# A change to a kernel

A Trainium2 kernel in raw Bass. Each change is traced through the code before it is run; then its result is given, and at the end why.

## The inputs

From the reference program:

~~~python
kernel_name = 'mk_conv_seq_d4_conv_nchw128_r2_a26876'
~~~

The reference program's inputs, by name, type and shape:

~~~text
x: float32 [4, 64, 32, 32]
L0_conv_w1: float32 [64, 64]
L0_conv_b1: float32 [64]
L0_conv_w2: float32 [64, 64]
L0_conv_b2: float32 [64]
L0_conv_w3: float32 [64, 64]
L0_conv_b3: float32 [64]
L0_conv_wd1: float32 [64, 64]
L0_conv_bd1: float32 [64]
L0_conv_wd2: float32 [64, 64]
L0_conv_bd2: float32 [64]
L0_conv_alpha: float32 []
L1_conv_w1: float32 [64, 64, 3, 3]
L1_conv_alpha1: float32 [1]
L1_conv_gamma1: float32 [64]
L1_conv_beta1: float32 [64]
L1_conv_w2: float32 [64, 64, 3, 3]
L1_conv_alpha2: float32 [1]
L1_conv_gamma2: float32 [64]
L1_conv_beta2: float32 [64]
L2_conv_w1: float32 [64, 64, 3, 3]
L2_conv_w2: float32 [64, 64, 3, 3]
L2_conv_gamma1: float32 [64]
L2_conv_beta1: float32 [64]
L2_conv_mean1: float32 [64]
L2_conv_var1: float32 [64]
L2_conv_gamma2: float32 [64]
L2_conv_beta2: float32 [64]
L2_conv_mean2: float32 [64]
L2_conv_var2: float32 [64]
L3_conv_w1: float32 [16, 64]
L3_conv_g1: float32 [16]
L3_conv_b1: float32 [16]
L3_conv_x_min: float32 [16, 4]
L3_conv_x_max: float32 [16, 4]
L3_conv_y_min: float32 [16, 4]
L3_conv_y_max: float32 [16, 4]
L3_conv_g2: float32 [64]
L3_conv_b2: float32 [64]
~~~

## The kernel

This version passes the check below. Parts that the changes do not touch are left out, as marked.

~~~python
from contextlib import ExitStack
import concourse.bass as bass
from concourse import mybir
F32 = mybir.dt.float32
BF16 = mybir.dt.bfloat16
F32R = mybir.dt.float32r
ALU = mybir.AluOpType
ACT = mybir.ActivationFunctionType
AX = mybir.AxisListType
NB, C, H, W = 4, 64, 32, 32
S2 = W // 2
HW = H * W
HALF = H * S2
JT = HW // 128
PITCH = S2 + 1
PAD = 1 + (H + 2) * PITCH + 1
OC, BOX = 16, 4
EPS = 1e-5
MAGIC = 12582912.0
QN, QP = -4.0, 3.0
LEVELS = 15.0
PIECES = 8
LSQ_G = float((C * C * 9 * QP) ** -0.5)
# ... lines 24 to 26 left out
P_COLS = 326
K_ID, K_SWAP, K_SUM8, K_AVGQ, K_IR, K_IR1, K_JW, K_JW1, K_MASK, K_PART, K_EPS = (
    0, 128, 256, 384, 512, 544, 576, 608, 640, 644, 652)
K_MAGIC = 653
K_COLS = 654
HEAD = 6
WA_COLS = 640 + HEAD
NA, NBW = 384, 192
WARM = 7
RELU_DVE = (15,)
SUM_POOL = (0, 1, 2, 3)
D_AFTER = 3
H_BANK, HT_BANK, AVG_BANK = 6, 4, 5
HT_BANKS = (4, 5)
F_BANKS = (6, 6, 4, 4, 5, 2, 0, 7)
F_AVG_BANK = 1
BANKS = ((6, 4, 5, 0), (7, 1, 2, 3))
def c_after(b):
    return 5
def b_after(b):
    return 1 if b == 0 else 0
def attention_uses():
    uses = [("C", 0), ("B", 0)]
    for b in range(NB):
        for t in range(JT):
            uses.append(("S", b * JT + t))
            if b == 0 and t == 1:
                uses.append(("D", 0))
            if b + 1 < NB and t in (b_after(b), c_after(b), D_AFTER):
                uses.append(({b_after(b): "B", c_after(b): "C", D_AFTER: "D"}[t], b + 1))
    return uses
def build(nc, x, wa, wconv, par, cst, out):
    uses = attention_uses()
    by_act, by_dve = [], []
    for n, (kind, _) in enumerate(uses):
        by_act.append((by_act[-1] if by_act else 0) + (kind != "D"))
        by_dve.append((by_dve[-1] if by_dve else 0) + (kind == "D"))
    act_after = {u: by_act[n] for n, u in enumerate(uses)}
    slot_of = {u: n % 3 for n, u in enumerate(uses)}
    with ExitStack() as ctx:
        def sb(name, shape, dt=F32):
            return ctx.enter_context(nc.sbuf_tensor(name, [128] + shape, dt))
        def sem(name):
            return ctx.enter_context(nc.semaphore(name))
        def sems(name, n):
            return [sem(f"{name}{i}") for i in range(n)]
        parm = sb("parm", [P_COLS])
        consts = sb("consts", [K_COLS])
        ident_bf = sb("ident_bf", [128], BF16)
        wq = sb("wq", [4, 6, 128], F32R)
        img = sb("img", [2, NB, PAD], F32R)
        spin = sb("spin", [512], BF16)
        y1 = sb("y1", [NB, HALF])
        box_t = sb("box_t", [3, C * H])
        rows_w = sb("rows_w", [OC, BOX * H])
        wraw = sb("wraw", [4, NA + NBW])
        wtmp = sb("wtmp", [2, NA + NBW])
        w1f = sb("w1f", [OC])
        w1p = sb("w1p", [3, OC], BF16)
        wp = sb("wp", [3, 2 * OC], BF16)
        nb2 = sb("nb2", [1])
        bd = sb("bd", [1])
# ... lines 89 to 117 left out
        def sa(name, shape, dt=F32):
            return att.enter_context(nc.sbuf_tensor(name, [128] + shape, dt))
# ... lines 120 to 140 left out
        x15 = sb("x15", [NB, HALF])
        q_in = sb("q_in", [2, HALF], BF16)
        xi = sb("xi", [NB, HALF], BF16)
        hs = sb("hs", [HALF])
# ... lines 145 to 147 left out
        ps = ctx.enter_context(nc.psum_tensor("ps", [128, 8, 512], F32))
        def slot(u):
            n = slot_of[u]
            return ps[:, 2 * n:2 * n + 2, :].rearrange("q a n -> q (a n)")
        y_of = (y1, y2, y3)
        def block_copy(q, half, copy):
            rows, m = slice(32 * q, 32 * q + 32), 32 * q + 16 * half
            return copy(hblk[rows, :, m:m + 16],
                        ps[rows, HT_BANKS[half], 256 * half:256 * half + 256].rearrange("q (m o) -> q o m", o=OC))
        def image(part, b, kh=1, ds=0, q=slice(0, 128)):
            first = 1 + PITCH * kh + ds
            return img[q, part, b, first:first + H * PITCH].rearrange("q (r s) -> q r s", s=PITCH)[:, :, 0:S2]
        def head(p):
            return wbc[:, 256 + p:257 + p]
        def as_rows(t):
            return t.rearrange("q (r s) -> q r s", s=S2)
        x_in = sems("x_in", NB)
        par_in, wa_in, cst_in, wconv_in = (sem(n) for n in ("par_in", "wa_in", "cst_in", "wconv_in"))
        w_sum, w_fold, w_val, biases = (sem(n) for n in ("w_sum", "w_fold", "w_val", "biases"))
        warm_zero, b_first = sem("warm_zero"), sem("b_first")
        wdd_in, edge_sum, edge_clip = sem("wdd_in"), sem("edge_sum"), sem("edge_clip")
        act_step, d_done = sem("act_step"), sem("d_done")
        bc_ready, d_ready, s_ready = sem("bc_ready"), sem("d_ready"), sem("s_ready")
        max_ready, rz_ready, dz_ready, pv_done = sem("max_ready"), sem("rz_ready"), sem("dz_ready"), sem("pv_done")
        gen = sems("gen", 3)
        hi_done, lo_done, sides_done = sem("hi_done"), sem("lo_done"), sem("sides_done")
        conv_done = sems("conv_done", 4)
        wq_ready = sems("wq_ready", 4)
        wq_zero, borders_zero, hblk_zero = (sem(n) for n in ("wq_zero", "borders_zero", "hblk_zero"))
        tanh_done, wmax_part, wmax_done = sem("tanh_done"), sem("wmax_part"), sem("wmax_done")
        rows_ready, cols_ready, cols_placed = sem("rows_ready"), sem("cols_ready"), sem("cols_placed")
        wp_ready, id_ready = sem("wp_ready"), sem("id_ready")
        ev_var, ev_sqrt, ev_ready = sem("ev_var"), sem("ev_sqrt"), sem("ev_ready")
        bn_stat, bn_own, bn_other, bn_var, bn_sqrt, bn_ready = (sems(n, 2) for n in (
            "bn_stat", "bn_own", "bn_other", "bn_var", "bn_sqrt", "bn_ready"))
        sum_ready = sem("sum_ready")
        q_relu, q_int, q_ready = sem("q_relu"), sem("q_int"), sem("q_ready")
        x15_ready, xi_ready, xi_up = sem("x15_ready"), sem("xi_ready"), sem("xi_up")
        h_raw, h_stat, h_all, h_var, h_sqrt, h_ab, h_ready = (sem(n) for n in (
            "h_raw", "h_stat", "h_all", "h_var", "h_sqrt", "h_ab", "h_ready"))
        tr_ready, hblk_act, hblk_dve = sem("tr_ready"), sem("hblk_act"), sem("hblk_dve")
        t_ready, ts_act, f_ready = sem("t_ready"), sem("ts_act"), sem("f_ready")
        xt_ready, xf_ready = sem("xt_ready"), sem("xf_ready")
        f_stat, f_avg, f_dev_done, f_sqr, f_vavg, f_var, f_sqrt, f_bias, f_scale, f_add = (sem(n) for n in (
            "f_stat", "f_avg", "f_dev_done", "f_sqr", "f_vavg", "f_var", "f_sqrt", "f_bias", "f_scale", "f_add"))
        f_lin, f_sum, f_out, f_out_pool = sem("f_lin"), sem("f_sum"), sem("f_out"), sem("f_out_pool")
        chain = sem("dve_chain")
        pchain = sem("pool_chain")
        stored, f_out_dve = sem("stored"), sem("f_out_dve")
        warm = spin[:]
        block = ctx.enter_context(nc.Block())
        @block.sync
        def _(sp):
            sp.dma_start(xd[:, 0, :], x[:, 0:HALF]).then_inc(x_in[0], 16)
            sp.wait_ge(wa_in, 16)
            sp.dma_start(wdd[:], wa[:, 256 + HEAD:WA_COLS]).then_inc(wdd_in, 16)
            sp.dma_start(parm[:], par).then_inc(par_in, 16)
            sp.dma_start(xd[:, 1, :], x[:, HALF:2 * HALF]).then_inc(x_in[1], 16)
            sp.dma_start(consts[:], cst).then_inc(cst_in, 16)
            for b in range(2, NB):
                sp.dma_start(xd[:, b, :], x[:, b * HALF:(b + 1) * HALF]).then_inc(x_in[b], 16)
            sp.dma_start(wraw[:].rearrange("q k n -> q (k n)"), wconv).then_inc(wconv_in, 16)
            for g in range(4):
                done = range(4 * (g + 1))
                by_dve = sum(o in RELU_DVE for o in done)
                by_pool = sum(o in SUM_POOL for o in done)
                sp.wait_ge(f_out_pool, by_pool)
                if len(done) > by_dve + by_pool:
                    sp.wait_ge(f_out, len(done) - by_dve - by_pool)
                if by_dve:
                    sp.wait_ge(f_out_dve, by_dve)
                sp.dma_start(out[:, 512 * g:512 * (g + 1)],
                             fo[:, 4 * g:4 * g + 4, :].rearrange("q o n -> q (o n)")).then_inc(stored, 16)
            sp.wait_ge(stored, 64)
        @block.tensor
        def _(pe):
            mm = nc.tensor.matmul
            pe.wait_ge(warm_zero, 1)
            def keep_warm(n):
                for _ in range(n):
                    mm(ps[:, 6, :], warm[:, 0:128], warm, start=True, stop=True)
            keep_warm(WARM)
            def wait_slot(n):
                if n >= 3:
                    if uses[n - 3][0] == "D":
                        pe.wait_ge(d_done, by_dve[n - 3])
                    else:
                        pe.wait_ge(act_step, by_act[n - 3])
                        if n == 4:
                            pe.wait_ge(b_first, 2)
# ... lines 238 to 286 left out
            def values(g):
                b, t = divmod(g, JT)
                y = ps[:, 6 + b % 2, :]
                if g == 0:
                    mm(y, wds[:], xd[:, b, :], start=True, stop=False)
                pe.wait_ge(dz_ready, g + 1)
                for p in range(2):
                    last = mm(y[64 * p:64 * p + 64, :], dz[:, g % 4, :], probs[:, g % 3, 512 * p:512 * p + 512],
                              start=False, stop=t == JT - 1)
                last.then_inc(pv_done, 1)
            pe.wait_ge(wa_in, 16)
            for n, (kind, i) in enumerate(uses):
                if kind == "S":
                    scores(n, i)
                    if i == 1:
                        pe.wait_ge(w_sum, 2)
                        mm(ps[:, 7, 0:64], wdd[0:64, 0:128], wds[0:64, 0:64], start=True, stop=True)
                        mm(ps[:, 7, 64:128], b3b[0:64, :], wds[0:64, 0:64], start=True, stop=True).then_inc(w_fold, 1)
                    if i % 2 and i >= 3:
                        values(i - 3)
                        values(i - 2)
                else:
                    project(n, kind, i)
            def arrived(k, b, part):
                if k == 3:
                    pe.wait_ge(q_ready, b + 1)
                else:
                    pe.wait_ge((hi_done, lo_done)[part], NB * k + b + 1)
            def main_taps(k, b, part, begin=True, stop=False):
                arrived(k, b, part)
                for kh in range(3):
                    last = mm(ps[:, BANKS[k % 2][b], :], wq[:, k, kh, :], image(part, b, kh),
                              start=begin and part == kh == 0, stop=stop and kh == 2)
                if stop:
                    last.then_inc(conv_done[k], 1)
            def side_taps(k, even, odd, begin=False, stop=False, stops=None):
                n, down = (3, 0) if k < 2 else (2, 1)
                last = (1 if k < 3 else 0, n - 1)
                for part in range(last[0] + 1):
                    for a in range(n):
                        ends = stops or ((even, odd) if stop else ())
                        end = (part, a) == last
                        o = mm(ps[:, BANKS[k % 2][odd], :], wq[64:128, k, 3 + a, :],
                               image(part, odd, a + down, -1, slice(64, 128)),
                               start=begin and part == a == 0, stop=end and odd in ends)
                        e = mm(ps[:, BANKS[k % 2][even], :], wq[0:64, k, 3 + a, :],
                               image(part, even, a, 1, slice(0, 64)), start=False, stop=end and even in ends)
                for i, last_tap in ((odd, o), (even, e)):
                    last_tap.then_inc(conv_done[k] if i in ends else sides_done, 1)
            swaps = [0]
            def swap_images():
                swaps[0] += 2
                pe.wait_ge(sides_done, swaps[0])
            def swap_image():
                swaps[0] += 1
                pe.wait_ge(sides_done, swaps[0])
            def convolve(k, b, begin=True):
                main_taps(k, b, 0, begin)
                if k < 3:
                    main_taps(k, b, 1, begin)
            def finish(k):
                side_taps(k, 0, 1)
                arrived(k, 3, 0)
                arrived(k, 3, 1)
                side_taps(k, 2, 3, begin=True)
                swap_images()
                side_taps(k, 1, 0, stop=True)
                swap_images()
                side_taps(k, 3, 2, stops=(2,))
                swap_image()
                main_taps(k, 3, 0, begin=False)
                main_taps(k, 3, 1, begin=False, stop=True)
            def keep_busy(n, bank):
                for _ in range(n):
                    mm(ps[:, bank, :], ident_bf[:], spin[:], start=True, stop=True)
            def average(k):
                spare = BANKS[1 - k][3]
                keep_busy(4, spare)
                pe.wait_ge(bn_stat[k], NB)
                mm(ps[:, BANKS[1 - k][1], 0:6 * NB], consts[:, K_SWAP:K_SWAP + 128],
                   st[:, k].rearrange("q b n -> q (b n)"), start=True, stop=True).then_inc(bn_other[k], 1)
                keep_busy((8, 11)[k], spare)
            pe.wait_ge(wq_ready[0], 5)
            pe.wait_ge(borders_zero, 3)
            pe.wait_ge(id_ready, 1)
            pe.wait_ge(gen[0], NB - 1)
            main_taps(0, 0, 0)
            main_taps(0, 0, 1)
            values(NB * JT - 2)
            pe.wait_ge(act_step, act_after[("S", NB * JT - 3)])
            main_taps(0, 1, 0)
            main_taps(0, 1, 1)
            values(NB * JT - 1)
            convolve(0, 2)
            pe.wait_ge(act_step, act_after[("S", NB * JT - 2)])
            finish(0)
            average(0)
            pe.wait_ge(wq_ready[1], 5)
            for b in range(NB - 1):
                convolve(1, b)
            finish(1)
            average(1)
            pe.wait_ge(wq_ready[2], 7)
            for b in range(NB - 1):
                convolve(2, b)
            finish(2)
            pe.wait_ge(wq_ready[3], 7)
            convolve(3, 0)
            convolve(3, 1)
            side_taps(3, 0, 1)
            swap_images()
            side_taps(3, 1, 0, stop=True)
            convolve(3, 2)
            arrived(3, 3, 0)
            side_taps(3, 2, 3, begin=True)
            swap_images()
            side_taps(3, 3, 2, stops=(2,))
            swap_image()
            main_taps(3, 3, 0, begin=False, stop=True)
            pe.wait_ge(wp_ready, 1)
            pe.wait_ge(id_ready, 1)
            def residual(b, s):
                col = xi[:, b, :].rearrange("q (r s) -> q r s", s=S2)[:, :, s]
                pick = ident_bf[:].rearrange("q (p o x) -> q p o x", p=2, x=BOX)
                for x_ in range(BOX):
                    last = mm(ps[32 * x_:32 * x_ + 32, BANKS[1][b], 32 * s:32 * s + 32], col, pick[:, :, :, x_],
                              start=True, stop=True)
                return last
            def bottleneck(*images):
                pe.wait_ge(xi_ready, images[-1] + 1)
                for i in range(3):
                    for b in images:
                        last = mm(ps[32 * b:32 * b + 32, H_BANK, :], wp[:, i, :], xi[:, b, :],
                                  start=i == 0, stop=i == 2)
                return last
            def residuals(b, h):
                pe.wait_ge(xi_ready, b + 1)
                for s in range(8 * h, 8 * h + 8):
                    last = residual(b, s)
                last.then_inc(xt_ready, 1)
# ... lines 427 to 433 left out
            mm(ps[:, AVG_BANK, 0:48], consts[:, K_SUM8:K_SUM8 + 128], h_parts[:].rearrange("q i n -> q (i n)"),
               start=True, stop=True).then_inc(h_all, 1)
            residuals(1, 1)
            keep_busy(2, BANKS[0][3])
# ... lines 438 to 453 left out
            def box_rows(g):
                pe.wait_ge(xf_ready, g + 1)
                for o in range(4 * g, 4 * g + 4):
                    last = mm(ps[:, BANKS[1][g], 128 * (o % 4):128 * (o % 4) + 128], hblk[:, o, :], rows_w[:, o, :],
                              start=True, stop=True)
                last.then_inc(t_ready, 1)
            def box_columns(g):
                pe.wait_ge(ts_act, g + 1)
                for o in range(4 * g, 4 * g + 4):
                    for x_ in range(BOX):
                        last = mm(ps[32 * x_:32 * x_ + 32, F_BANKS[o // 2], 128 * (o % 4):128 * (o % 4) + 128],
                                  ts[:, o, 32 * x_:32 * x_ + 32],
                                  cols_blk[:, BOX * o + x_].rearrange("q b j -> q (b j)"), start=True, stop=True)
                    if o % 2:
                        last.then_inc(f_ready, 1)
            def final_means(h):
                pe.wait_ge(f_stat, h + 1)
                mm(ps[:, F_AVG_BANK, 0:48], consts[:, K_AVGQ:K_AVGQ + 128],
                   st2[:, 8 * h:8 * h + 8, :].rearrange("q o n -> q (o n)"), start=True, stop=True).then_inc(f_avg, 1)
            def final_variances(h):
                pe.wait_ge(f_sqr, h + 1)
                mm(ps[:, F_AVG_BANK, 64:80], consts[:, K_AVGQ:K_AVGQ + 128],
                   f_sq[:, 8 * h:8 * h + 8, :].rearrange("q o n -> q (o n)"), start=True, stop=False)
                mm(ps[:, F_AVG_BANK, 64:80], consts[:, K_AVGQ:K_AVGQ + 128],
                   st2[:, 8 * h:8 * h + 8, 2:6:3], start=False, stop=True).then_inc(f_vavg, 1)
            box_rows(0)
            box_rows(1)
# ... lines 481 to 491 left out
        def _(act):
            act.dma_start(wbc[:], wa[:, 0:256 + HEAD]).then_inc(wa_in, 16)
            def run(o, i, f, **kw):
                return nc.scalar.activation(o, i, f, **kw)
            def b_out(b):
                act.wait_ge(bc_ready, 2 * b + 1)
                run(b32[:, b % 2, :], slot(("B", b)), ACT.Identity, bias=head(P_B1)).then_inc(act_step, 1)
            def c_out(b):
                act.wait_ge(bc_ready, 2 * b + 2)
                run(c32[:, b % 2, :], slot(("C", b))[:, 0:HALF], ACT.Identity, bias=nb2[:], scale=-1.0)\
                    .then_inc(act_step, 1)
            def exponentials(g):
                act.wait_ge(max_ready, g + 1)
                if g >= 3:
                    act.wait_ge(pv_done, g - 2)
                run(probs[:, g % 3, :], slot(("S", g)), ACT.Exp, bias=nmax[:, g:g + 1], scale=-1.0,
                    accum_out=zsum[:, g:g + 1]).then_inc(act_step, 1)
            def image_out(k, b, src, func, **kw):
                run(image(0, b), as_rows(src), func, **kw).then_inc(hi_done, 1)
                run(y_of[k][:, b, :], src, func, **kw).then_inc(gen[k], 1)
            def block0_out(b):
                act.wait_ge(pv_done, JT * (b + 1))
                image_out(0, b, ps[:, 6 + b % 2, :], ACT.Identity, bias=bd[:])
# ... lines 515 to 555 left out
            def inner(b):
                act.wait_ge(conv_done[2], b + 1)
                act.wait_ge(gen[2], b + 1)
                run(tmp[:, b, :], ps[:, BANKS[0][b], :], ACT.Relu, bias=ev_bias[:, 0:1], scale=ev_scale[:, 0:1])\
                    .then_inc(q_relu, 1)
            def outer_out(b):
                act.wait_ge(sum_ready, b + 1)
                image_out(2, b, tmp[:, b, :], ACT.Relu, bias=bn_b[:, 1:2])
            def outer_clip(b):
                act.wait_ge(xi_up, b + 1)
                run(xi[:, b, :], tmpo[:, b, :], ACT.Relu, bias=consts[:, K_MAGIC:K_MAGIC + 1]).then_inc(xi_ready, 1)
# ... lines 567 to 572 left out
            def x_out(b):
                act.wait_ge(xt_ready, 2 * (b + 1))
                run(xf[:, :, 32 * b:32 * b + 32], ps[:, BANKS[1][b], :].rearrange("q (j o) -> q o j", o=OC), ACT.Copy,
                    scale=1.0 / LEVELS).then_inc(xf_ready, 1)
            def rows_out(g):
                act.wait_ge(t_ready, g + 1)
                run(ts[:, 4 * g:4 * g + 4, :].rearrange("q o n -> q (o n)"), ps[:, BANKS[1][g], :], ACT.Copy)\
                    .then_inc(ts_act, 1)
            act.wait_ge(rows_ready, PIECES)
            x_out(0)
            act.wait_ge(h_var, 1)
            run(h_std[:], hmv[:, 1:2], ACT.Sqrt, bias=consts[:, K_EPS:K_EPS + 1], scale=LEVELS ** -2).then_inc(h_sqrt, 1)
            act.wait_ge(h_ab, 2)
            for half in range(2):
# ... lines 587 to 591 left out
            for half in range(2):
                act.wait_ge(tr_ready, half + 1)
                for q in range(2):
                    block_copy(q, half, lambda o, i: run(o, i, ACT.Copy)).then_inc(hblk_act, 1)
            x_out(1)
            rows_out(0)
# ... lines 598 to 602 left out
            def final_sqrt(h):
                act.wait_ge(f_var, h + 1)
                run(f_std[:, 8 * h:8 * h + 8], f_v[:, 8 * h:8 * h + 8], ACT.Sqrt, bias=consts[:, K_EPS:K_EPS + 1],
                    scale=1.0 / 64).then_inc(f_sqrt, 1)
# ... lines 607 to 613 left out
            def final_relu(o):
                act.wait_ge(f_add, o + 1 - len(SUM_POOL))
                run(fo[:, o, :], fo[:, o, :], ACT.Relu, bias=f_b[:, o:o + 1]).then_inc(f_out, 1)
# ... lines 617 to 626 left out
        def _(dve):
            V = nc.vector
            links = [0]
            def link(ins):
                links[0] += 1
                ins.then_inc(chain, 1)
                dve.wait_ge(chain, links[0])
            V.memset(warm, 0.0).then_inc(warm_zero, 1)
            images = img[:].rearrange("q i b n -> q (i b) n").bitcast(F32)
            V.memset(images[:, :, 0:1 + PITCH], 0.0).then_inc(borders_zero, 1)
            V.memset(images[:, :, PAD - 1 - PITCH:PAD], 0.0).then_inc(borders_zero, 1)
            V.memset(images[:, :, 2 * PITCH:2 * PITCH + H * PITCH].rearrange("q i (r s) -> q i r s", s=PITCH)[:, :, :, 0], 0.0)\
                .then_inc(borders_zero, 1)
            dve.wait_ge(wa_in, 16)
            V.tensor_scalar(nb2[:], head(P_B2), -1.0, None, ALU.mult).then_inc(biases, 1)
            V.tensor_tensor(bd[:], head(P_BD1), head(P_BD2), ALU.add).then_inc(biases, 1)
            V.tensor_copy(b3b[:], head(P_B3).to_broadcast([128, 128])).then_inc(w_sum, 1)
            def first_half_of_b():
                dve.wait_ge(bc_ready, 2)
                for cols in (slice(0, 128), slice(128, HALF)):
                    V.tensor_scalar(b32[:, 0, cols], slot(("B", 0))[:, cols], head(P_B1), None, ALU.add)\
                        .then_inc(b_first, 1)
            def value_weights():
                dve.wait_ge(w_fold, 1)
                alpha = head(P_ALPHA)
                V.tensor_scalar(wval[:], ps[:, 7, 0:64], alpha, None, ALU.mult).then_inc(w_val, 1)
                link(V.tensor_scalar(brow[:], ps[:, 7, 64:128], alpha, None, ALU.mult))
            def d_out(b):
                dve.wait_ge(d_ready, b + 1)
                if b >= 2:
                    dve.wait_ge(dz_ready, JT * (b - 1))
                both = slot(("D", b)).rearrange("q (p n) -> q p n", p=2)[:, :, 0:256]
                V.tensor_tensor(d32[:, b % 2].rearrange("q (p t) c -> q p t c", p=2),
                                both.rearrange("q p (t c) -> q p t c", c=C),
                                brow[:].unsqueeze(1).unsqueeze(1).to_broadcast([128, 2, JT // 2, C]), ALU.add)\
                    .then_inc(d_done, 1)
            def normalise(g):
                b, t = divmod(g, JT)
                dve.wait_ge(act_step, act_after[("S", g)])
                V.reciprocal(rz[:, g:g + 1], zsum[:, g:g + 1]).then_inc(rz_ready, 1)
                dve.wait_ge(rz_ready, g + 1)
                if t == 0:
                    dve.wait_ge(d_done, b + 1)
                if g >= 4:
                    dve.wait_ge(pv_done, g - 3)
                V.tensor_scalar(dz[:, g % 4, :], d32[:, b % 2, t, :], rz[:, g:g + 1], None, ALU.mult)\
                    .then_inc(dz_ready, 1)
            def low_part(k, b):
                dve.wait_ge(hi_done, NB * k + b + 1)
                dve.wait_ge(gen[k], b + 1)
                V.tensor_tensor(image(1, b), as_rows(y_of[k][:, b, :]), image(0, b).bitcast(F32), ALU.subtract)\
                    .then_inc(lo_done, 1)
            def place_b(k, src, nbw):
                for half in range(2):
                    q = slice(64 * half, 64 * half + 64)
                    o = slice(64 * (1 - half), 64 * (1 - half) + 64)
                    yield wq[q, k, 3:3 + nbw, o], src[q, NA:NA + 64 * nbw].rearrange("q (a n) -> q a n", n=64)
            def lsq_parts():
                dve.wait_ge(par_in, 16)
                la = parm[:, P_LA:P_LA + 2]
                link(V.tensor_scalar(lsq_t[:], la, LSQ_G, None, ALU.mult))
                link(V.tensor_tensor(lsq[:], la, lsq_t[:], ALU.subtract))
            def lsq_scale():
                link(V.tensor_tensor(lsq[:], lsq_t[:], lsq[:], ALU.add))
                link(V.reciprocal(lsq_r[:], lsq[:]))
            def lsq_gains():
                link(V.tensor_tensor(lsq_sq[:], lsq[:], lsq[:], ALU.mult))
                link(V.tensor_tensor(lsq_gain[:], lsq[:], parm[:, P_L1G:P_L1G + 2], ALU.mult))
            def inner_variances():
                link(V.tensor_scalar(ev_add[:], parm[:, P_L2V:P_L2V + 2], EPS, None, ALU.add))
                V.reciprocal(ev_var_r[:], ev_add[:]).then_inc(ev_var, 1)
            def lsq_clip(k):
                dve.wait_ge(wconv_in, 16)
                link(V.tensor_scalar(wtmp[:, k, :], wraw[:, k, :], lsq_r[:, k:k + 1], QP, ALU.mult, ALU.min))
            def lsq_round(k):
                w = wtmp[:, k, :]
                link(V.tensor_scalar(w, w, QN, MAGIC, ALU.max, ALU.add))
            def lsq_main(k):
                dve.wait_ge(wq_zero, 1)
                V.tensor_scalar(wq[:, k, 0:3, :], wtmp[:, k, 0:NA].rearrange("q (a n) -> q a n", n=128), MAGIC, None,
                                ALU.subtract).then_inc(wq_ready[k], 3)
            def lsq_side(k):
                for o, i in place_b(k, wtmp[:, k, :], 3):
                    V.tensor_scalar(o, i, MAGIC, None, ALU.subtract).then_inc(wq_ready[k], 1)
            def tanh_max(k):
                dve.wait_ge(tanh_done, k - 1)
                V.tensor_reduce(wmax[:, k - 2:k - 1], wraw[:, k, 0:NA], AX.X, ALU.max, apply_absolute_value=True)\
                    .then_inc(wmax_part, 1)
            def tanh_scale():
                dve.wait_ge(wmax_done, 1)
                link(V.tensor_scalar(wden[:], wmax_all[:], 2.0, None, ALU.mult))
                link(V.reciprocal(wden[:], wden[:]))
            def tanh_weights(k):
                n = NA + 128
                w = wtmp[:, k - 2, 0:n]
                dve.wait_ge(wq_ready[k - 2], 5)
                link(V.tensor_scalar(w, wraw[:, k, 0:n], wden[:, k - 2:k - 1], 0.5, ALU.mult, ALU.add))
                link(V.tensor_scalar(w, w, LEVELS, MAGIC, ALU.mult, ALU.add))
                V.tensor_scalar(wq[:, k, 0:3, :], w[:, 0:NA].rearrange("q (a n) -> q a n", n=128), MAGIC,
                                LEVELS / 2, ALU.subtract, ALU.subtract).then_inc(wq_ready[k], 3)
                for o, i in place_b(k, w, 2):
                    V.tensor_scalar(o, i, MAGIC, LEVELS / 2, ALU.subtract, ALU.subtract).then_inc(wq_ready[k], 1)
                dve.wait_ge(wq_ready[k], 5)
                V.memset(wq[0:64, k, 0, 64:128].bitcast(F32), 0.0).then_inc(wq_ready[k], 1)
                V.memset(wq[64:128, k, 2, 0:64].bitcast(F32), 0.0).then_inc(wq_ready[k], 1)
            first_half_of_b()
            dve.wait_ge(wdd_in, 16)
            V.tensor_tensor(wds[:], wdd[:, 128:256], wdd[:, 256:384], ALU.add).then_inc(w_sum, 1)
            for kind, i in uses:
                if kind == "D" and i >= 1:
                    d_out(i)
                if kind != "S":
                    continue
                b, t = divmod(i, JT)
                dve.wait_ge(s_ready, i + 1)
                V.tensor_reduce(nmax[:, i:i + 1], slot(("S", i)), AX.X, ALU.min).then_inc(max_ready, 1)
                if i == 0:
                    value_weights()
# ... lines 745 to 777 left out
            def normalisation(k):
                c = slice(k, k + 1)
                both = ps[:, BANKS[1 - k][1]:BANKS[1 - k][2] + 1, 0:6 * NB]
                V.tensor_copy(both[:, 1, :], st[:, k].rearrange("q b n -> q (b n)")).then_inc(bn_own[k], 1)
                dve.wait_ge(bn_own[k], 1)
                dve.wait_ge(bn_other[k], 1)
                V.bn_aggr(mv[:, k, :], both).then_inc(bn_var[k], 1)
                dve.wait_ge(bn_var[k], 1)
                link(V.scalar_tensor_tensor(bn_mg[:, c], mv[:, k, 0:1], -1.0, lsq_gain[:, c], ALU.mult, ALU.mult))
                dve.wait_ge(bn_sqrt[k], 1)
                link(V.reciprocal(bn_rstd[:, c], bn_std[:, c]))
                V.tensor_tensor(bn_a[:, c], bn_rstd[:, c], lsq_gain[:, c], ALU.mult).then_inc(bn_ready[k], 1)
                V.scalar_tensor_tensor(bn_b[:, c], bn_mg[:, c], bn_rstd[:, c], parm[:, P_L1B + k:P_L1B + k + 1],
                                       ALU.mult, ALU.add).then_inc(bn_ready[k], 1)
                dve.wait_ge(bn_ready[k], 2)
            def inner_normalisation():
                eg, eb, em = (parm[:, p:p + 2] for p in (P_L2G, P_L2B, P_L2M))
                dve.wait_ge(ev_sqrt, 1)
                link(V.tensor_tensor(ev_gain[:], ev_rstd[:], eg, ALU.mult))
                link(V.tensor_tensor(ev_shift[:], em, ev_gain[:], ALU.mult))
                link(V.tensor_tensor(ev_add[:], eb, ev_shift[:], ALU.subtract))
                link(V.tensor_scalar(ev_bias[:], ev_add[:], LEVELS, None, ALU.mult))
                link(V.tensor_scalar(ev_scale[:, 0:1], ev_gain[:, 0:1], 2.0, None, ALU.mult))
                V.tensor_scalar(ev_scale[:, 1:2], ev_gain[:, 1:2], 2.0 / LEVELS, None, ALU.mult).then_inc(ev_ready, 1)
                dve.wait_ge(ev_ready, 1)
            def link_stats(k, b):
                dve.wait_ge(conv_done[k], b + 1)
                V.bn_stats(st[:, k, b, :], ps[:, BANKS[k][b], :]).then_inc(bn_stat[k], 1)
                dve.wait_ge(bn_stat[k], b + 1)
            for b in range(NB - 1):
                link_stats(0, b)
            link_stats(0, 3)
            normalisation(0)
            for b in range(NB):
                low_part(1, b)
            tanh_weights(2)
            tanh_weights(3)
            inner_normalisation()
            for b in range(NB):
                link_stats(1, b)
            normalisation(1)
            def add_residual(b):
                V.scalar_tensor_tensor(tmp[:, b, :], ps[:, BANKS[1][b], :], bn_a[:, 1:2], y1[:, b, :],
                                       ALU.mult, ALU.add).then_inc(sum_ready, 1)
            def round_inner(b):
                v = tmp[:, b, :]
                dve.wait_ge(q_relu, b + 1)
                V.tensor_scalar(q_in[:, b % 2, :], v, MAGIC, MAGIC, ALU.add, ALU.subtract).then_inc(q_int, 1)
                dve.wait_ge(q_int, b + 1)
                V.tensor_scalar(image(0, b), as_rows(q_in[:, b % 2, :]), LEVELS, None, ALU.min).then_inc(q_ready, 1)
            def outer(b):
                v = tmpo[:, b, :]
                dve.wait_ge(conv_done[3], b + 1)
                dve.wait_ge(x15_ready, b + 1)
                link(V.scalar_tensor_tensor(v, ps[:, BANKS[1][b], :], ev_scale[:, 1:2], x15[:, b, :],
                                            ALU.mult, ALU.add))
                if b < NB - 1:
                    V.tensor_scalar(v, v, MAGIC, MAGIC + LEVELS, ALU.add, ALU.min).then_inc(xi_up, 1)
                    return
                link(V.tensor_scalar(xi[:, b, :], v, MAGIC, MAGIC, ALU.add, ALU.subtract))
                dve.wait_ge(xi_ready, b)
                V.tensor_scalar(xi[:, b, :], xi[:, b, :], 0.0, LEVELS, ALU.max, ALU.min).then_inc(xi_ready, 1)
            add_residual(0)
            add_residual(1)
            add_residual(2)
            low_part(2, 0)
            add_residual(3)
            low_part(2, 1)
            low_part(2, 2)
            low_part(2, 3)
            for b in range(NB):
                round_inner(b)
            for b in range(NB):
                outer(b)
            dve.wait_ge(h_raw, 1)
            link(V.bn_stats(hst[:], ps[:, H_BANK, :]))
            V.tensor_tensor(h_parts[:], hst[:].unsqueeze(1).to_broadcast([128, 8, 6]),
                            consts[:, K_PART:K_PART + 8].unsqueeze(2).to_broadcast([128, 8, 6]), ALU.mult)\
                .then_inc(h_stat, 1)
            link(V.tensor_scalar(h_gain[:], parm[:, P_G1:P_G1 + 1], 1.0 / LEVELS, None, ALU.mult))
            dve.wait_ge(h_all, 1)
            V.bn_aggr(hmv[:], ps[:, AVG_BANK, 0:48]).then_inc(h_var, 1)
            dve.wait_ge(h_var, 1)
# ... lines 861 to 866 left out
            dve.wait_ge(hblk_zero, 1)
            for half in range(2):
                dve.wait_ge(tr_ready, half + 1)
                for q in range(2, 4):
                    block_copy(q, half, V.tensor_copy).then_inc(hblk_dve, 1)
            def box(o):
                return ps[:, F_BANKS[o // 2], 128 * (o % 4):128 * (o % 4) + 128]
            def final_stats(o):
                dve.wait_ge(f_ready, o // 2 + 1 if o >= 8 else 2 * (o // 4) + 2)
                return V.bn_stats(st2[:, o, :], box(o))
            def eight(h):
                return slice(8 * h, 8 * h + 8)
            def both(h, first, n=3):
                return ps[:, F_AVG_BANK, first:first + 8 * n].rearrange("q (o n) -> q o n", n=n)
            def final_deviations(h):
                c = eight(h)
                dve.wait_ge(f_avg, h + 1)
                dve.wait_ge(f_stat, h + 1)
                link(V.tensor_reduce(f_mean[:, c], both(h, 0, 6)[:, :, 1:5:3], AX.X, ALU.add))
                V.tensor_tensor(f_dev[:, c], st2[:, c, 1:5:3], f_mean[:, c].unsqueeze(2).to_broadcast([128, 8, 2]),
                                ALU.subtract).then_inc(f_dev_done, 1)
                dve.wait_ge(f_dev_done, h + 1)
                V.scalar_tensor_tensor(f_sq[:, c], f_dev[:, c], 64.0, f_dev[:, c], ALU.mult, ALU.mult)\
                    .then_inc(f_sqr, 1)
            def final_variance(h):
                dve.wait_ge(f_vavg, h + 1)
                V.tensor_reduce(f_v[:, eight(h)], both(h, 64, 2), AX.X, ALU.add).then_inc(f_var, 1)
            def final_scale(h):
                c, p = eight(h), slice(P_G2 + 8 * h, P_G2 + 8 * h + 8)
                dve.wait_ge(f_sqrt, h + 1)
                link(V.reciprocal(f_rstd[:, c], f_std[:, c]))
                V.tensor_tensor(f_a[:, c], f_rstd[:, c], parm[:, p], ALU.mult).then_inc(f_scale, 1)
                dve.wait_ge(f_scale, h + 1)
            def final_shift(h):
                c, p = eight(h), slice(P_BT2 + 8 * h, P_BT2 + 8 * h + 8)
                link(V.tensor_tensor(f_mg[:, c], f_mean[:, c], f_a[:, c], ALU.mult))
                V.tensor_tensor(f_b[:, c], parm[:, p], f_mg[:, c], ALU.subtract).then_inc(f_bias, 1)
            def final_sum(o):
                V.scalar_tensor_tensor(fo[:, o, :], box(o), f_a[:, o:o + 1], xf[:, o, :], ALU.mult, ALU.add)\
                    .then_inc(f_add, 1)
            def final_relu(o):
                dve.wait_ge(f_bias, 2)
                dve.wait_ge(f_add, o + 1 - len(SUM_POOL))
                V.tensor_scalar(fo[:, o, :], fo[:, o, :], f_b[:, o:o + 1], 0.0, ALU.add, ALU.max)\
                    .then_inc(f_out_dve, 1)
# ... lines 912 to 932 left out
                final_sum(o)
            for o in RELU_DVE:
                final_relu(o)
        @block.gpsimd
        def _(pool):
            G = nc.gpsimd
            links = [0]
            def link(ins):
                links[0] += 1
                ins.then_inc(pchain, 1)
                pool.wait_ge(pchain, links[0])
            G.memset(wq[:].bitcast(F32), 0.0).then_inc(wq_zero, 1)
            pool.wait_ge(wq_zero, 1)
            pool.wait_ge(cst_in, 16)
            G.tensor_copy(ident_bf[:], consts[:, K_ID:K_ID + 128]).then_inc(id_ready, 1)
            pool.wait_ge(id_ready, 1)
            def pieces(t):
                n = C * W // PIECES
                return [t[:, n * p:n * (p + 1)] for p in range(PIECES)]
            def edge(i, offset, table):
                n = C // PIECES
                for p in range(PIECES):
                    G.tensor_tensor(edge_buf[i][:, n * W * p:n * W * (p + 1)].rearrange("q (k j) -> q k j", j=W),
                                    parm[:, offset + n * p:offset + n * (p + 1)].unsqueeze(2).to_broadcast([128, n, W]),
                                    consts[:, table:table + W].unsqueeze(1).to_broadcast([128, n, W]), ALU.add)\
                        .then_inc(edge_sum, 1)
                pool.wait_ge(edge_sum, PIECES * (i + 1))
                for v in pieces(edge_buf[i]):
                    G.tensor_scalar(v, v, 1.0, 0.0, ALU.min, ALU.max).then_inc(edge_clip, 1)
            pool.wait_ge(par_in, 16)
            w1 = parm[:, P_W1:P_W1 + OC]
            link(G.memset(wp[:], 0.0))
            link(G.tensor_copy(w1p[:, 0, :], w1))
            link(G.tensor_tensor(w1f[:], w1, w1p[:, 0, :], ALU.subtract))
            link(G.tensor_copy(w1p[:, 1, :], w1f[:]))
            link(G.tensor_tensor(w1p[:, 2, :], w1f[:], w1p[:, 1, :], ALU.subtract))
            link(G.tensor_copy(wp[0:64, :, 0:OC], w1p[0:64]))
            G.tensor_copy(wp[64:128, :, OC:2 * OC], w1p[64:128]).then_inc(wp_ready, 1)
            pool.wait_ge(wp_ready, 1)
            edge(0, P_XMAX, K_IR1)
            edge(1, P_XMIN, K_IR)
            edge(2, P_YMAX, K_JW1)
            edge(3, P_YMIN, K_JW)
            pool.wait_ge(edge_clip, 4 * PIECES)
            for hi, lo in zip(pieces(edge_buf[2]), pieces(edge_buf[3])):
                G.tensor_tensor(lo, hi, lo, ALU.subtract).then_inc(cols_ready, 1)
            for hi, lo in zip(pieces(edge_buf[0]), pieces(edge_buf[1])):
                G.tensor_tensor(hi, hi, lo, ALU.subtract).then_inc(rows_ready, 1)
            pool.wait_ge(wmax_part, 2)
            G.partition_all_reduce(wmax_all[:], wmax[:], 128, bass.bass_isa.ReduceOp.max).then_inc(wmax_done, 1)
            pool.wait_ge(wmax_done, 1)
            pool.wait_ge(pv_done, NB * JT)
            G.memset(hblk[:], 0.0).then_inc(hblk_zero, 1)
            pool.wait_ge(hblk_zero, 1)
            pool.wait_ge(ev_ready, 1)
            for b in range(NB):
                pool.wait_ge(gen[2], b + 1)
                G.tensor_scalar(x15[:, b, :], y3[:, b, :], LEVELS, ev_bias[:, 1:2], ALU.mult, ALU.add)\
                    .then_inc(x15_ready, 1)
            def pool_sum(o):
                pool.wait_ge(f_lin, SUM_POOL.index(o) + 1)
                G.tensor_tensor(fo[:, o, :], fo[:, o, :], xf[:, o, :], ALU.add).then_inc(f_sum, 1)
                pool.wait_ge(f_sum, SUM_POOL.index(o) + 1)
                G.tensor_scalar(fo[:, o, :], fo[:, o, :], 0.0, None, ALU.max).then_inc(f_out_pool, 1)
            pool.wait_ge(xf_ready, NB)
            for o in SUM_POOL:
                pool_sum(o)
def constants():
# ... lines 1001 to 1003 left out
    k[:, K_ID:K_ID + 128] = np.eye(128)
    k[:, K_SWAP:K_SWAP + 128] = q[:, None] == (q[None] + 64) % 128
    k[:, K_SUM8:K_SUM8 + 128] = q[:, None] % 16 == q[None] % 16
    k[:, K_AVGQ:K_AVGQ + 128] = (q[:, None] // 32 == q[None] // 32) / 64
# ... lines 1008 to 1019 left out
def kernel(**inputs):
# ... lines 1021 to 1025 left out
    def twice(m, axis=0):
        return np.concatenate([m, m], axis=axis)
    l0 = {n: a["L0_conv_" + n] for n in ("w1", "w2", "w3", "wd1", "wd2")}
    def diagonal(m):
        z = np.zeros_like(m)
        return np.concatenate([np.concatenate([m, z], axis=1), np.concatenate([z, m], axis=1)])
    def column(v, n=1):
        return np.tile(np.ravel(v), n)[:, None]
    head = [column(a["L0_conv_" + n], 2) for n in ("b1", "b2", "b3", "bd1", "bd2")]
    head.append(column(a["L0_conv_alpha"], 128))
    wa = np.concatenate([twice(twice(l0["w1"].T), 1), diagonal(l0["w2"].T)] + head + [
        twice(twice(l0["w3"]), 1), diagonal(l0["wd1"].T), diagonal(l0["wd2"].T)], axis=1)
    def taps(w, picks):
        t = w.transpose(1, 2, 3, 0)
        return np.concatenate([np.concatenate([t[:, kh, kw, :] for kh, kw in picks[p]], axis=1) for p in range(2)])
# ... lines 1041 to 1046 left out
    def everywhere(v):
        return np.broadcast_to(np.ravel(v)[None], (128, np.size(v)))
# ... lines 1049 to 1061 left out
    args = [nc.dram_tensor(n, v.shape, mybir.dt.from_np(v.dtype), kind="ExternalInput").ap() for n, v in sent.items()]
    args.append(nc.dram_tensor("out", (128, OC * 128), F32, kind="ExternalOutput").ap())
# ... lines 1064 to 1068 left out
~~~

## The check

Each version is built for the chip and then run in the instruction-level simulator with its race detector on. The run must end, and the outputs must be finite and agree with the reference within bounds. A version can fail by a data race, a semaphore race, a deadlock, NaN or inf, wrong values, a read of memory that it has not written, or a refusal by the build. The simulator fills memory that was never written with NaN and refuses most reads of bytes that still belong to an earlier tile. The race detector takes semaphore waits and drains, with what follows from them, as order. Queue order serves between TensorE's matmuls and transposes, except in the row-tile case below; on another engine it does not order a compute instruction's write after an earlier compute instruction's read, whatever the distance. It also counts as data races, when nothing orders them, two engines on one PSUM bank and 32-partition quadrant, reads included; two matmuls from different row tiles of one tiling mode into one bank and quadrant; and two Pool instructions in which different Q7 cores both read or both write the same 16 partitions, the cores being counted from each operand's start partition. A wait on an engine's compute instruction covers its earlier compute instructions. Most reads of SBUF or PSUM bytes last written under another tensor's name are refused, padding included.

## Change 1, to the kernel above

~~~diff
--- before.py
+++ after.py
@@ -73,7 +73,11 @@
         parm = sb("parm", [P_COLS])
         consts = sb("consts", [K_COLS])
         ident_bf = sb("ident_bf", [128], BF16)
-        wq = sb("wq", [4, 6, 128], F32R)
+        wq = sb("wq", [2, 6, 128], F32R)
+        w2 = sb("w2", [5, 192], F32R)
+        w3 = sb("w3", [3, 192], BF16)
+        w3x = sb("w3x", [3, 192], BF16)
+        img3 = sb("img3", [NB, PAD], BF16)
         img = sb("img", [2, NB, PAD], F32R)
         spin = sb("spin", [512], BF16)
         y1 = sb("y1", [NB, HALF])
@@ -157,6 +161,9 @@
         def image(part, b, kh=1, ds=0, q=slice(0, 128)):
             first = 1 + PITCH * kh + ds
             return img[q, part, b, first:first + H * PITCH].rearrange("q (r s) -> q r s", s=PITCH)[:, :, 0:S2]
+        def image3(b, kh=1, ds=0, q=slice(0, 128)):
+            first = 1 + PITCH * kh + ds
+            return img3[q, b, first:first + H * PITCH].rearrange("q (r s) -> q r s", s=PITCH)[:, :, 0:S2]
         def head(p):
             return wbc[:, 256 + p:257 + p]
         def as_rows(t):
@@ -172,7 +179,7 @@
         gen = sems("gen", 3)
         hi_done, lo_done, sides_done = sem("hi_done"), sem("lo_done"), sem("sides_done")
         conv_done = sems("conv_done", 4)
-        wq_ready = sems("wq_ready", 4)
+        wq_ready, w3x_in, img3_zero = sems("wq_ready", 4), sem("w3x_in"), sem("img3_zero")
         wq_zero, borders_zero, hblk_zero = (sem(n) for n in ("wq_zero", "borders_zero", "hblk_zero"))
         tanh_done, wmax_part, wmax_done = sem("tanh_done"), sem("wmax_part"), sem("wmax_done")
         rows_ready, cols_ready, cols_placed = sem("rows_ready"), sem("cols_ready"), sem("cols_placed")
@@ -207,6 +214,9 @@
             for b in range(2, NB):
                 sp.dma_start(xd[:, b, :], x[:, b * HALF:(b + 1) * HALF]).then_inc(x_in[b], 16)
             sp.dma_start(wraw[:].rearrange("q k n -> q (k n)"), wconv).then_inc(wconv_in, 16)
+            sp.wait_ge(wq_ready[3], 4)
+            for half in range(2):
+                sp.dma_start(w3x[64 * half:64 * half + 64], w3[64 - 64 * half:128 - 64 * half]).then_inc(w3x_in, 16)
             for g in range(4):
                 done = range(4 * (g + 1))
                 by_dve = sum(o in RELU_DVE for o in done)
@@ -312,27 +322,53 @@
                     pe.wait_ge(q_ready, b + 1)
                 else:
                     pe.wait_ge((hi_done, lo_done)[part], NB * k + b + 1)
+            def main_weights(k, b, kh):
+                if k < 2:
+                    return wq[:, k, kh, :]
+                if k == 2:
+                    return w2[:, kh, 64 * (b % 2):64 * (b % 2) + 128]
+                return (w3, w3x)[b % 2][:, kh, 0:128]
+            def side_weights(k, b, q, a):
+                if k < 2:
+                    return wq[q, k, 3 + a, :]
+                return w2[q, 3 + a, 64 * (b % 2):64 * (b % 2) + 128]
             def main_taps(k, b, part, begin=True, stop=False):
                 arrived(k, b, part)
+                if k == 3 and b % 2:
+                    pe.wait_ge(w3x_in, 32)
                 for kh in range(3):
-                    last = mm(ps[:, BANKS[k % 2][b], :], wq[:, k, kh, :], image(part, b, kh),
+                    last = mm(ps[:, BANKS[k % 2][b], :], main_weights(k, b, kh),
+                              image(part, b, kh) if k < 3 else image3(b, kh),
                               start=begin and part == kh == 0, stop=stop and kh == 2)
                 if stop:
                     last.then_inc(conv_done[k], 1)
             def side_taps(k, even, odd, begin=False, stop=False, stops=None):
                 n, down = (3, 0) if k < 2 else (2, 1)
-                last = (1 if k < 3 else 0, n - 1)
-                for part in range(last[0] + 1):
+                last = (1, n - 1)
+                for part in range(2):
                     for a in range(n):
                         ends = stops or ((even, odd) if stop else ())
                         end = (part, a) == last
-                        o = mm(ps[:, BANKS[k % 2][odd], :], wq[64:128, k, 3 + a, :],
+                        o = mm(ps[:, BANKS[k % 2][odd], :], side_weights(k, odd, slice(64, 128), a),
                                image(part, odd, a + down, -1, slice(64, 128)),
                                start=begin and part == a == 0, stop=end and odd in ends)
-                        e = mm(ps[:, BANKS[k % 2][even], :], wq[0:64, k, 3 + a, :],
+                        e = mm(ps[:, BANKS[k % 2][even], :], side_weights(k, even, slice(0, 64), a),
                                image(part, even, a, 1, slice(0, 64)), start=False, stop=end and even in ends)
                 for i, last_tap in ((odd, o), (even, e)):
                     last_tap.then_inc(conv_done[k] if i in ends else sides_done, 1)
+            def side_taps3(even, odd, begin=(), stop=()):
+                top, low = slice(0, 64), slice(64, 128)
+                pe.wait_ge(w3x_in, 32)
+                for a in range(2):
+                    for to_even in (True, False):
+                        for b in (even, odd):
+                            q = low if to_even == (b == even) else top
+                            o = top if to_even else low
+                            last = mm(ps[o, BANKS[1][b], :], (w3, w3x)[b % 2][q, a, 128:192],
+                                      image3(b, a + 1, -1, q) if to_even else image3(b, a, 1, q),
+                                      start=b in begin and a == 0, stop=b in stop and a == 1)
+                            if a == 1 and not to_even and b in stop:
+                                last.then_inc(conv_done[3], 1)
             swaps = [0]
             def swap_images():
                 swaps[0] += 2
@@ -386,22 +422,18 @@
                 convolve(1, b)
             finish(1)
             average(1)
-            pe.wait_ge(wq_ready[2], 7)
+            pe.wait_ge(wq_ready[2], 8)
             for b in range(NB - 1):
                 convolve(2, b)
             finish(2)
-            pe.wait_ge(wq_ready[3], 7)
-            convolve(3, 0)
-            convolve(3, 1)
-            side_taps(3, 0, 1)
-            swap_images()
-            side_taps(3, 1, 0, stop=True)
-            convolve(3, 2)
+            pe.wait_ge(wq_ready[3], 4)
+            pe.wait_ge(img3_zero, 1)
+            main_taps(3, 0, 0)
+            main_taps(3, 1, 0)
+            side_taps3(0, 1, stop=(0, 1))
+            main_taps(3, 2, 0)
             arrived(3, 3, 0)
-            side_taps(3, 2, 3, begin=True)
-            swap_images()
-            side_taps(3, 3, 2, stops=(2,))
-            swap_image()
+            side_taps3(2, 3, begin=(3,), stop=(2,))
             main_taps(3, 3, 0, begin=False, stop=True)
             pe.wait_ge(wp_ready, 1)
             pe.wait_ge(id_ready, 1)
@@ -719,16 +751,32 @@
             def tanh_weights(k):
                 n = NA + 128
                 w = wtmp[:, k - 2, 0:n]
+                taps = w[:, 0:NA].rearrange("q (a n) -> q a n", n=128)
+                sides = w[:, NA:n].rearrange("q (a n) -> q a n", n=64)
+                def out(o, i):
+                    V.tensor_scalar(o, i, MAGIC, LEVELS / 2, ALU.subtract, ALU.subtract).then_inc(wq_ready[k], 1)
+                def zero(o):
+                    V.memset(o, 0.0).then_inc(wq_ready[k], 1)
                 dve.wait_ge(wq_ready[k - 2], 5)
                 link(V.tensor_scalar(w, wraw[:, k, 0:n], wden[:, k - 2:k - 1], 0.5, ALU.mult, ALU.add))
                 link(V.tensor_scalar(w, w, LEVELS, MAGIC, ALU.mult, ALU.add))
-                V.tensor_scalar(wq[:, k, 0:3, :], w[:, 0:NA].rearrange("q (a n) -> q a n", n=128), MAGIC,
-                                LEVELS / 2, ALU.subtract, ALU.subtract).then_inc(wq_ready[k], 3)
-                for o, i in place_b(k, w, 2):
-                    V.tensor_scalar(o, i, MAGIC, LEVELS / 2, ALU.subtract, ALU.subtract).then_inc(wq_ready[k], 1)
-                dve.wait_ge(wq_ready[k], 5)
-                V.memset(wq[0:64, k, 0, 64:128].bitcast(F32), 0.0).then_inc(wq_ready[k], 1)
-                V.memset(wq[64:128, k, 2, 0:64].bitcast(F32), 0.0).then_inc(wq_ready[k], 1)
+                dve.wait_ge(wq_zero, 3)
+                if k == 3:
+                    out(w3[:, :, 0:128], taps)
+                    out(w3[:, 0:2, 128:192], sides)
+                    dve.wait_ge(wq_ready[3], 2)
+                    zero(w3[0:64, 0, 64:128])
+                    zero(w3[64:128, 2, 0:64])
+                    return
+                out(w2[:, 0:3, 0:128], taps)
+                out(w2[:, 0:3, 128:192], taps[:, :, 0:64])
+                out(w2[0:64, 3:5, 64:128], sides[0:64])
+                out(w2[64:128, 3:5, 0:64], sides[64:128])
+                out(w2[64:128, 3:5, 128:192], sides[64:128])
+                dve.wait_ge(wq_ready[2], 5)
+                zero(w2[0:64, 0, 64:128].bitcast(F32))
+                zero(w2[64:128, 2, 0:64].bitcast(F32))
+                zero(w2[64:128, 2, 128:192].bitcast(F32))
             first_half_of_b()
             dve.wait_ge(wdd_in, 16)
             V.tensor_tensor(wds[:], wdd[:, 128:256], wdd[:, 256:384], ALU.add).then_inc(w_sum, 1)
@@ -804,15 +852,14 @@
                 dve.wait_ge(conv_done[k], b + 1)
                 V.bn_stats(st[:, k, b, :], ps[:, BANKS[k][b], :]).then_inc(bn_stat[k], 1)
                 dve.wait_ge(bn_stat[k], b + 1)
-            for b in range(NB - 1):
+            inner_normalisation()
+            for b in range(NB):
                 link_stats(0, b)
-            link_stats(0, 3)
             normalisation(0)
             for b in range(NB):
                 low_part(1, b)
             tanh_weights(2)
             tanh_weights(3)
-            inner_normalisation()
             for b in range(NB):
                 link_stats(1, b)
             normalisation(1)
@@ -824,7 +871,7 @@
                 dve.wait_ge(q_relu, b + 1)
                 V.tensor_scalar(q_in[:, b % 2, :], v, MAGIC, MAGIC, ALU.add, ALU.subtract).then_inc(q_int, 1)
                 dve.wait_ge(q_int, b + 1)
-                V.tensor_scalar(image(0, b), as_rows(q_in[:, b % 2, :]), LEVELS, None, ALU.min).then_inc(q_ready, 1)
+                V.tensor_scalar(image3(b), as_rows(q_in[:, b % 2, :]), LEVELS, None, ALU.min).then_inc(q_ready, 1)
             def outer(b):
                 v = tmpo[:, b, :]
                 dve.wait_ge(conv_done[3], b + 1)
@@ -845,6 +892,7 @@
             low_part(2, 1)
             low_part(2, 2)
             low_part(2, 3)
+            dve.wait_ge(img3_zero, 1)
             for b in range(NB):
                 round_inner(b)
             for b in range(NB):
@@ -942,7 +990,9 @@
                 ins.then_inc(pchain, 1)
                 pool.wait_ge(pchain, links[0])
             G.memset(wq[:].bitcast(F32), 0.0).then_inc(wq_zero, 1)
-            pool.wait_ge(wq_zero, 1)
+            G.memset(w2[:].bitcast(F32), 0.0).then_inc(wq_zero, 1)
+            G.memset(w3[:], 0.0).then_inc(wq_zero, 1)
+            pool.wait_ge(wq_zero, 3)
             pool.wait_ge(cst_in, 16)
             G.tensor_copy(ident_bf[:], consts[:, K_ID:K_ID + 128]).then_inc(id_ready, 1)
             pool.wait_ge(id_ready, 1)
@@ -981,6 +1031,8 @@
             pool.wait_ge(wmax_part, 2)
             G.partition_all_reduce(wmax_all[:], wmax[:], 128, bass.bass_isa.ReduceOp.max).then_inc(wmax_done, 1)
             pool.wait_ge(wmax_done, 1)
+            G.memset(img3[:], 0.0).then_inc(img3_zero, 1)
+            pool.wait_ge(img3_zero, 1)
             pool.wait_ge(pv_done, NB * JT)
             G.memset(hblk[:], 0.0).then_inc(hblk_zero, 1)
             pool.wait_ge(hblk_zero, 1)
~~~

### Trace

1. The diff, in order.
 - `wq` shrinks to two kernels. New are `w2` [5,192] F32R, `w3` and `w3x` [3,192] BF16, and `img3` [NB, PAD] BF16.
 - `image3` is a view of `img3`. Semaphores `w3x_in` and `img3_zero` are new.
 - SP copies the swapped halves of `w3` into `w3x` after `wq_ready[3]` reaches 4.
 - PE: `main_weights`, `side_weights`, and `side_taps3` in place of `side_taps` for k = 3. Waits become 8 and 4, and the k = 3 swap waits go.
 - DVE: `tanh_weights` is rewritten, `inner_normalisation()` moves ahead of `link_stats(0, ...)`, `round_inner` writes `image3`, and a wait on `img3_zero` is added.
 - Pool: memsets of `w2`, `w3` and `img3`; `wq_zero` now reaches 3.

2. Space. PAD = 1 + 34*17 + 1 = 580. `wq` falls from 12288 to 6144 bytes per partition. `w2` adds 3840, `w3` and `w3x` 1152 each, `img3` 4640. Net growth is 4640 bytes. The allocations on omitted lines prevent a total.

3. Is every byte of `w2` right for both parities? For k = 2 the image stays in its old layout. Even b takes columns 0:128 and odd b takes 64:192. For main taps, columns 0:128 hold `taps` and 128:192 repeat `taps[:, :, 0:64]`. An odd image therefore puts the odd-column result on partitions 0:64 and the even-column one on 64:128. Side rows 0:64 hold `sides[0:64]` at 64:128, zero elsewhere; rows 64:128 hold `sides[64:128]` at 0:64 and 128:192, zero at 64:128. Slice 64:192 then gives rows 0:64 [sides, 0] and rows 64:128 [0, sides], the swapped form of the old matrix. The old zero blocks were (0:64, kh 0, 64:128) and (64:128, kh 2, 0:64). The three `zero` calls cover both, and the copy at 128:192.

4. Counts. For k = 2 there are five `out` calls, then `wait_ge(wq_ready[2], 5)`, then three zeros: 8, matching PE's 8. For k = 3 there are two outs, a wait for 2, and two zeros: 4, matching PE and SP. The outs overwrite Pool zeros only after `wait_ge(wq_zero, 3)`, and the Pool issues exactly three increments. PE and SP receive the Pool's zeros through that wait and `wq_ready`.

5. `lsq_main` still waits `wq_zero` for 1 while three increments now exist. Could the `w2` memset meet it before the `wq` memset is done? The memsets all come from Pool in order, start on partition 0, and have equal core shares. The Trainium skill's GPSIMD reference says an instruction completes only when all eight cores are done, and each core takes N+1 after its share of N. So completion of the second implies the first on every core, and a value of 1 means `wq` is zeroed. The three tensors are distinct and the three memsets all start on partition 0, so the memsets do not conflict.

6. `w3x`. Half 0 copies `w3[64:128]` to rows 0:64; half 1 copies `w3[0:64]` to 64:128. Both are BF16 to BF16 between SBUF tensors, so no cast is asked of a queue that cannot do one. Each adds 16 and PE waits for the full 32, so no partial DMA count is used. SP's wait for `wq_ready[3]` depends on DVE `tanh_weights(3)`, not on an output store, so no cycle is closed here. Column block 128:192 of row 2 is copied too; Pool zeroed it.

7. `side_taps3(0, 1)`. For each a:
 - to_even, b=0: rows 64:128, output 0:64, bank 7, `image3(0, a+1, -1)`.
 - to_even, b=1: rows 0:64, output 0:64, bank 1, same shift, `w3x`.
 - to odd, b=0: rows 0:64, output 64:128, bank 7, `image3(0, a, 1)`.
 - to odd, b=1: rows 64:128, output 64:128, bank 1.
 In bank 7 row tile 64 writes only quadrants 0-1 and row tile 0 only quadrants 2-3; bank 1 has the reverse fixed pairing. No bank and quadrant receives two row tiles in this mode. The old code needed swap waits because every side tap wrote all 128 partitions; those waits may go. The main taps use the full array, another mode, with queue order on PE.

8. Values of step 7. Odd image 1 has its odd columns on rows 0:64, as step 3 gives, and `w3x[0:64]` equals `w3[64:128]`, the weights for odd-column inputs to even outputs. The shift and kh match the old `a + down` with -1, and `a` with +1. Main taps use `w3x[:, kh, 0:128]`, so outputs return to the normal layout that `x15` and `xi` expect. `ev_bias` and `ev_scale` column 0 must be equal in both halves. The parameter packing is left out, so this is not decided, though the channel vectors printed in `head` are doubled.

9. Start bits. Images 0, 1 and 2 open with `main_taps`, start at kh 0. Image 3 opens in `side_taps3(2, 3, begin=(3,), stop=(2,))`: at a = 0 one start covers quadrants 0-1 and another quadrants 2-3 of bank 3. By the Trainium skill's PSUM page the clear is confined to the quadrants written, so neither start erases the other. `main_taps(3, 3, 0, begin=False, stop=True)` then adds. `conv_done[3]` takes 1 (b=0), 2 (b=1), 3 (b=2), 4 (b=3); `outer(b)` waits b+1. Each increment sits on that image's last matmul.

10. `img3`. Pool memsets it whole, DVE waits `img3_zero` before the first `round_inner`, and PE waits it before `main_taps(3, 0, 0)`. Interiors are ordered by `q_ready` b+1; `arrived(3, 3, 0)` precedes `side_taps3(2, 3)`. Pool's memset needs only `wmax_part` and earlier Pool work, none of it downstream of `img3_zero`. Values are integers 0 to 15 and weights are half-integers within 7.5, exact in BF16. Both operands of the k = 3 matmuls are BF16.

11. `q_in` reuse: `round_inner(2)` overwrites slot 0, read by the `image3(0)` write. `wait_ge(q_int, 2)` in `round_inner(1)` is on a later DVE instruction and covers that read.

12. Can the moved `inner_normalisation()` hang? It waits `ev_sqrt`, which ACT raises on an omitted line. If that line followed ACT's wait for `bn_var[0]`, a cycle would result; the order is not shown. The printed input side, `ev_var`, comes from `inner_variances`, whose call is also omitted. Its link count is taken at issue, so after the move each chain wait still matches its own increment. `ev_ready` still gets one increment, only earlier, and Pool just waits for 1. Where `ev_*` lie in memory is omitted as well. This stays a residual risk without printed support.

13. Bank 3 and its fellows before conv 3: `add_residual` reads of banks 7, 1, 2 and 3 precede all `round_inner` calls on DVE, and `q_ready` carries that order to PE. No sharing violation.

14. Weighing. No printed line yields a fault. The riskiest new access is the pair of row tiles writing one bank without a wait in `side_taps3`, closed by `o = top if to_even else low` with the matching choice of `q`. The unseen ACT position of `ev_sqrt` is the main remaining doubt. The forecast is a pass.

Verdict before the run: it passes the check (chance of passing: 80 in 100).

### Result

The version passed the check. It also gave the right result on a Trainium2 chip.

## Why change 1 passed

A near version read memory that it had not written, or went out of bounds:

~~~text
RuntimeError: Attempt to read data for sbuf tensor w3 (id: 11) accessed memory that's partially uninitialized
~~~

From that version to this one:

~~~diff
--- before.py
+++ after.py
@@ -761,4 +761,5 @@
                 link(V.tensor_scalar(w, wraw[:, k, 0:n], wden[:, k - 2:k - 1], 0.5, ALU.mult, ALU.add))
                 link(V.tensor_scalar(w, w, LEVELS, MAGIC, ALU.mult, ALU.add))
+                dve.wait_ge(wq_zero, 3)
                 if k == 3:
                     out(w3[:, :, 0:128], taps)
@@ -768,5 +769,4 @@
                     zero(w3[64:128, 2, 0:64])
                     return
-                dve.wait_ge(wq_zero, 2)
                 out(w2[:, 0:3, 0:128], taps)
                 out(w2[:, 0:3, 128:192], taps[:, :, 0:64])
@@ -992,5 +992,6 @@
             G.memset(wq[:].bitcast(F32), 0.0).then_inc(wq_zero, 1)
             G.memset(w2[:].bitcast(F32), 0.0).then_inc(wq_zero, 1)
-            pool.wait_ge(wq_zero, 2)
+            G.memset(w3[:], 0.0).then_inc(wq_zero, 1)
+            pool.wait_ge(wq_zero, 3)
             pool.wait_ge(cst_in, 16)
             G.tensor_copy(ident_bf[:], consts[:, K_ID:K_ID + 128]).then_inc(id_ready, 1)
~~~

The easiest place to break was the copy of `w3` into `w3x`. The DVE writes `w3[:, :, 0:128]` and `w3[:, 0:2, 128:192]`. The `zero` calls touch only columns 0 to 127. Row 2, columns 128:192 gets no value from these. No matmul reads it either: main taps use `0:128`, and `side_taps3` uses `a` of 0 and 1. The SP transfer `w3[64 - 64 * half:128 - 64 * half]` does read it, because it takes whole rows.

The line that keeps this right is `G.memset(w3[:], 0.0)`. `dve.wait_ge(wq_zero, 3)`, now ahead of `if k == 3:`, puts that zeroing before the DVE writes. SP's `sp.wait_ge(wq_ready[3], 4)` then puts it before the copy.

The near version had neither the memset nor that wait on the k = 3 path. Its message names `w3` as "partially uninitialized", which fits the one gap of 64 columns. The message does not name the reader; it is likely the SP copy, the only printed read of that block.

The deciding rule is the check's: a DMA copy's read of memory that was never written is refused, even if the value is not used. No chip run of the near version is shown; by the printed code the copied block reaches no matmul.

The trace in hindsight. Step 6 decided it: "Column block 128:192 of row 2 is copied too; Pool zeroed it." Step 4 supplied the order, through `wait_ge(wq_zero, 3)` and `wq_ready`. 

Step 14 put the greatest risk on the row tiles in `side_taps3` and did not name this block again.

Steps 2, 8 and 12 met left-out lines: the space total, the packing of the channel parameters, and the ACT order behind `ev_sqrt` with the call of `inner_variances`. The pass settles that the build fits, that the values agree and that the moved `inner_normalisation()` does not hang.

To carry over. When a change copies a whole tensor that is filled in pieces, list the pieces against the full shape and check that any gap is written, and ordered before the copy, even if no later matmul reads it.
